# A change to a kernel

A Trainium2 kernel in raw Bass. Each change is traced through the code before it is run; then its result is given, and at the end why.

## The inputs

From the reference program:

~~~python
kernel_name = 'mk_xattn_ffn_d1_seqx_r4_b9a22c'
~~~

The reference program's inputs, by name, type and shape:

~~~text
x: float32 [4, 512, 512]
ctx_1024: float32 [4, 512, 256]
L0_xattn_Wq: float32 [512, 512]
L0_xattn_bq: float32 [512]
L0_xattn_Wk: float32 [256, 512]
L0_xattn_bk: float32 [512]
L0_xattn_Wv: float32 [256, 512]
L0_xattn_bv: float32 [512]
L0_xattn_Wkv_dca: float32 [256, 1024]
L0_xattn_bkv_dca: float32 [1024]
L0_xattn_qn_w: float32 [32]
L0_xattn_qn_b: float32 [32]
L0_xattn_kn_w: float32 [32]
L0_xattn_kn_b: float32 [32]
L0_xattn_kn_dca_w: float32 [32]
L0_xattn_kn_dca_b: float32 [32]
L0_xattn_Wo: float32 [512, 512]
L0_xattn_bo: float32 [512]
L0_ffn_lut: float32 [16]
L0_ffn_gate_idx: int32 [1376, 512]
L0_ffn_up_idx: int32 [1376, 512]
L0_ffn_down_idx: int32 [512, 1376]
~~~

## The kernel

This version passes the check below. Parts that the changes do not touch are left out, as marked.

~~~python
from contextlib import ExitStack
import concourse.bass as bass
from concourse import mybir
F32 = mybir.dt.float32
F16 = mybir.dt.float16
I32 = mybir.dt.int32
ALU = mybir.AluOpType
ACT = mybir.ActivationFunctionType
AX_X = mybir.AxisListType.X
AX_XY = mybir.AxisListType.XY
P = 128
B, S, D = 4, 512, 512
KD = 256
H, HD = 16, 32
DCA = 16
INTER = 1376
NLUT = 16
T = S // P
KQ, KC = D // P, KD // P
G = H * HD // P
# ... lines 21 to 25 left out
IT = -(-INTER // P)
LAST = INTER - (IT - 1) * P
WCOLS = 2 * KQ * INTER + IT * D
NCH = 3 * IT
NJ, NR4 = 4, 4
STAGES, EARLY = 3, 1
QK_SCALE = float(HD) ** -0.5
WS = 256.0
EPS_X, EPS_H = 1e-5, 1e-6
SQ = HD + 1
# ... lines 36 to 39 left out
def gate_up_at(which, i, it):
    return block_at(it) + (which * KQ + i) * (P if it < IT - 1 else LAST)
def down_at(it):
    return block_at(it + 1) - D
# ... lines 44 to 49 left out
PIECES = ([(kind, it, half) for it in range(IT) for kind in ("gate", "up") for half in (0, 1)]
# ... lines 51 to 83 left out
MD = B * DCA
# ... lines 85 to 88 left out
def nth(batch, per, k):
    base, ahead = batch
    return base * per + (ahead * per + k)
# ... lines 92 to 96 left out
    return max(i for i, (kind, tile) in enumerate(units_of(batch)) if kind != "q" or tile <= t) + 1
def xattn_ffn(nc, A, out):
    nc.disable_value_cache = True
    ctx = ExitStack()
    with ctx:
        def sb(name, shape, dt):
            return ctx.enter_context(nc.sbuf_tensor(name, shape, dt))
        wf_hi = sb("wf_hi", [P, WCOLS], F16)
        wf_lo = sb("wf_lo", [P, WCOLS], F16)
# ... lines 106 to 109 left out
        wo = [sb(f"wo{i}", [P, G, D], F16) for i in range(2)]
        b16 = sb("b16", [P, D], F16)
        sel = {n: sb("sel_" + n, [P, P], F16) for n in ("q", "k", "d", "o")}
# ... lines 113 to 163 left out
        xT2 = tiles16(KQ)
# ... lines 165 to 168 left out
        x2 = cut(T * D).rearrange("p (t n) -> p t n", t=T)
        a_h = at[0]
        hT = tiles16(IT)
        ln2 = [arena[:, a_h + i * D:a_h + (i + 1) * D] for i in range(T)]
# ... lines 173 to 177 left out
        sg = [cut(D) for _ in range(2)]
        aT = [[qT[i][:, g, :] for g in range(G)] for i in range(2)]
# ... lines 180 to 188 left out
        x_first = [xs[0], xs[1], x2[:, 0, :], x2[:, 1, :]]
# ... lines 190 to 198 left out
        sum_q = cut(KQ * H).rearrange("p (k h) -> p k h", k=KQ)
# ... lines 200 to 209 left out
        l_idx = [wf_lo[:, i_at + i * 2 * STEP:i_at + (i + 1) * 2 * STEP].bitcast(I32) for i in range(STAGES)]
        l_c = [wf_lo[:, c_at + i * P:c_at + (i + 1) * P].rearrange("p (q k) -> p q k", q=NJ) for i in range(2)]
        l_small = wf_lo[:, c_at + 2 * P:WCOLS].bitcast(F32)
        eye4, eye4b = l_small[:, 0:32], l_small[:, 32:64]
        lut_w, lut_l, l_j = (l_small[:, 64 + 4 * i:68 + 4 * i] for i in range(3))
        lut_h = l_small[:, 76:78].bitcast(F16)
        assert i_at >= 0
# ... lines 217 to 225 stand in the diff
        names = """wq_in0 wq_in1 wq_in2 wq_in3 wk_in wv_in wd_in wo_in bias_in ln_in bv_in lut_in idx_in0 idx_in1 idx_in2
            idx_16 rep_in0 rep_in1
            ident_set eye_set caug_zero ind_set selb_set sel_set pat_set pool_chain dve_chain lut_ready j_set pick_set par_set bvs_set
            wq_sum wq_cent wq_hi wq_lo wk_sum wk_cent wk_hi wk_lo wv_hi wv_lo wd_sum wd_cent wd_hi wd_lo wo_hi wo_lo
            b_sum b_cent b_hi b_lo
            sq_eps oh_set oh_used l_out
            x_in0 x_in1 x_in2 x_in3 ctx_in res_in0 res_in1 res_in2 res_in3 out_stored0 out_stored1 out_stored2 out_stored3
            cT_hi cT_lo cd_in cd_hi cd_lo kd_set vd_in
            stat1 mean1 var1 rstd1 xn1 ps1 hi1 lo1 st1 xt1 stat2 mean2 var2 rstd2 xn2 ps2 hi2 lo2 st2 xt2
            proj_done v_done v_evac sq_set hsum_set hrstd_set qn_set tr_ps tr_hi tr_lo
            S_done max_set extra_set S_exp dca_max sd_set ed_set den_set ln_set shift_set c_hi c_set aug_ps aug_set
            ST_done probs_set pv_done aT_hi aT_lo wo_done x2_set
            gate_done up_done tanh_set gate_used h_set h_hi h_lo down_done down_evac""".split() + [f"idx_out{it}" for it in range(IT)]
        s = {n: ctx.enter_context(nc.semaphore(n)) for n in names}
        heads = lambda a: a.rearrange("p (h d) -> p h d", d=HD)
        rows = lambda it: P if it < IT - 1 else LAST
# ... lines 242 to 245 left out
        def _(sp):
            def load_x(t, src, dst):
                sp.dma_start(dst, src).then_inc(s[f"x_in{t}"], 16)
            flat = A["x"].rearrange("b s n -> (b s n)")
            flat_out = out.rearrange("b s n -> (b s n)")
            tile_of = lambda a, first: a[bass.ds(first, P * D)].rearrange("(p n) -> p n", n=D)
            xaddr = lambda base, ahead, t: base * (S * D) + (ahead * (S * D) + t * (P * D))
            def load_idx(it):
                if it >= STAGES:
                    sp.wait_ge(s["idx_16"], it - STAGES + 1)
                m = rows(it)
                gate_up = A["idx"][:, 0:2 * KQ * INTER].rearrange("p (i n) -> p i n", i=2 * KQ)[:, :, it * P:it * P + m]
                down = A["idx"][:, 2 * KQ * INTER + it * D:2 * KQ * INTER + (it + 1) * D]
                dst = l_idx[it % STAGES]
                sp.dma_start(dst[:, 0:2 * KQ * m].rearrange("p (i n) -> p i n", i=2 * KQ), gate_up).then_inc(s[f"idx_in{it % STAGES}"], 16)
                sp.dma_start(dst[:, 2 * KQ * m:2 * KQ * m + D], down).then_inc(s[f"idx_in{it % STAGES}"], 16)
            def store_idx(it):
                cols = slice(block_at(it), block_at(it + 1))
                sp.wait_ge(s["idx_16"], it + 1)
                sp.dma_start(idx16[:, cols], wf_hi[:, cols]).then_inc(s[f"idx_out{it}"], 16)
                if it + STAGES < IT:
                    load_idx(it + STAGES)
            def load_rep(c):
                lo, hi = CHUNKS[c]
                if c % 3 == 0:
                    sp.wait_ge(s[f"idx_out{c // 3}"], 16)
                if c >= 2:
                    sp.wait_ge(s["oh_set"], NJ * (c - 1))
                src = idx16[:, lo:hi].rearrange("(g k) n -> k g n", g=NR4)
                for r in range(NR4):
                    dst = l_rep[c % 2][r * 32:(r + 1) * 32, 0:NR4 * (hi - lo)].rearrange("p (g n) -> p g n", g=NR4)
                    sp.dma_start(dst, src).then_inc(s[f"rep_in{c % 2}"], 16)
            by_chunk = lambda name: A[name].rearrange("(k p) n -> p k n", p=P)
            load_x(0, tile_of(flat, xaddr(0, 0, 0)), x_first[0])
            for k in range(KQ):
                sp.dma_start(st_q[:, k, :], by_chunk("Wq")[:, k, :]).then_inc(s[f"wq_in{k}"], 16)
# ... lines 282 to 285 left out
            sp.dma_start(st_kv[0].rearrange("p (k n) -> p k n", k=KC), by_chunk("Wk")).then_inc(s["wk_in"], 16)
            sp.dma_start(st_kv[1].rearrange("p (k n) -> p k n", k=KC), by_chunk("Wv")).then_inc(s["wv_in"], 16)
            sp.dma_start(ctx_first.rearrange("p (k n) -> p k n", k=KC),
                         A["ctxT"][0].rearrange("(k p) n -> p k n", p=P)).then_inc(s["ctx_in"], 16)
            sp.dma_start(st_d, by_chunk("Wkv_dca")).then_inc(s["wd_in"], 16)
# ... lines 291 to 293 left out
            for i, name in enumerate(("qn_w", "qn_b", "kn_w", "kn_b", "kn_dca_w", "kn_dca_b")):
                sp.dma_start(st_ln[:, i, :], row(name, 0, HD).to_broadcast([P, HD])).then_inc(s["ln_in"], 16)
            sp.dma_start(bvm, A["bv"]).then_inc(s["bv_in"], 16)
            sp.dma_start(bvd, A["bvd"]).then_inc(s["bv_in"], 16)
# ... lines 298 to 303 left out
            sp.wait_ge(s["wd_lo"], 1)
            sp.dma_start(st_o.rearrange("p (k n) -> p k n", k=G), by_chunk("Wo")).then_inc(s["wo_in"], 16)
            def turn(kind, t, bt):
                st, dst = (x_st, xT) if kind == 1 else (x2_st, xT2)
                sp.wait_ge(s[f"hi{kind}"], nth(bt, T, t + 1))
                sp.dma_start_transpose(dst[0][:, :, t * P:(t + 1) * P], st[0][t]).then_inc(s[f"xt{kind}"], 16)
                sp.wait_ge(s[f"st{kind}"], nth((bt[0], bt[1] - 1) if kind == 1 else bt, T, t + 1))
                sp.dma_start_transpose(dst[1][:, :, t * P:(t + 1) * P], st[1][t]).then_inc(s[f"xt{kind}"], 16)
            def dca_values(bt):
                sp.wait_ge(s["v_evac"], nth_value(bt, len(values_of(bt))))
                b = sum(bt)
                sp.dma_start(v_sb[0:DCA, 0, :], vd[b * DCA:(b + 1) * DCA, :]).then_inc(s["vd_in"], 16)
            next_x = {4: (0, 1), 21: (2,), 24: (3,)}
            turn_x = {21: 0, 24: 1, 27: 2, 30: 3}
            for c in range(2, NCH):
# ... lines 319 to 325 left out
                for t in next_x.get(c, ()):
                    if t < 2:
                        sp.wait_ge(s["ps1"], T)
# ... lines 329 to 331 left out
            def load_residual(t, src):
                sp.dma_start(x2[:, t, :], src[:, t, :]).then_inc(s[f"res_in{t}"], 16)
            sp.wait_ge(s["oh_used"], NJ * NCH)
# ... lines 335 to 337 left out
            def load_context(b, done):
                sp.wait_ge(s["pv_done"], done)
                sp.dma_start(ctx_raw.rearrange("p (k n) -> p k n", k=KC),
                             A["ctxT"][bass.ds(b, 1)].rearrange("a (k p) n -> p (a k) n", p=P)).then_inc(s["ctx_in"], 16)
            load_context(1, G * T)
            def store(f, t):
                dst = tile_of(flat_out, (xaddr(f, 0, t)))
                sp.wait_ge(s["down_evac"], (f * T + (t + 1)))
                sp.dma_start(dst, x2[:, t, :]).then_inc(s[f"out_stored{t}"], 16)
            def replace(f, t, src):
                store(f, t)
                sp.wait_ge(s[f"out_stored{t}"], f * 16 + 16)
                load_residual(t, src)
            for b in range(B - 2):
                src = [tile_of(flat, (xaddr(b, 2, t))) for t in range(T)]
                res = residual_row((b + 1))
                for t in range(T):
                    turn(2, t, (b, 0))
# ... lines 356 to 359 left out
                for t in range(T):
                    turn(1, t, (b, 2))
# ... lines 362 to 365 left out
                for t in range(2, T):
                    replace(b, t, res)
                load_context((b + 2), (b * (G * T) + 2 * G * T))
            last = residual_row(B - 1)
            for t in range(T):
                turn(2, t, (B - 2, 0))
# ... lines 372 to 381 stand in the diff
            turns = [0]
            def take_wait():
                turns[0] = turns[0] % 4 + 1
                pool.tensor_tensor(idle[:, turns[0]:turns[0] + 1], mhalf[:, 0:1], mhalf[:, 0:1], ALU.mult)
            def link(ins):
                n[0] += 1
# ... lines 388 to 398 left out
            for i in range(2):
                last = pool.memset(sqs[i][:, :, HD:SQ], EPS_H * WS * WS)
            last.then_inc(s["sq_eps"], 1)
            pool.wait_ge(s["ident_set"], 2)
            pool.tensor_tensor(eye4, ident[:, 0:32], ident[:, 32:64], ALU.add).then_inc(s["eye_set"], 1)
            link(pool.memset(sel["o"][0:64, :], 0.0))
            link(pool.memset(sel["o"][64:P, :], 1.0 / 32))
            pool.memset(caug[:, :, :, :, :, :].rearrange("p t j e w c -> p (t j e w c)"), 0.0).then_inc(s["caug_zero"], 1)
            def selectors():
                pool.wait_ge(s["selb_set"], 1)
                pick = lambda i, n: sel_b[:, i:i + 1].to_broadcast([P, n])
                pool.tensor_scalar(sel["q"][:, :], pick(0, P), 1.0 / 8, 0.0, ALU.mult, ALU.add)
                pool.tensor_scalar(sel["k"][:, :], pick(1, P), 1.0 / 8, 0.0, ALU.mult, ALU.add)
                pool.tensor_scalar(sel["d"][:, 0:MD], pick(2, MD), 1.0 / 8, 0.0, ALU.mult, ALU.add).then_inc(s["sel_set"], 1)
                link(pool.tensor_tensor(eye4b, ident[:, 64:96], ident[:, 96:128], ALU.add))
                pool.tensor_tensor(eye4, eye4, eye4b, ALU.add).then_inc(s["eye_set"], 1)
                pool.wait_ge(s["eye_set"], 2)
            def convert(it):
# ... lines 417 to 422 left out
                pool.tensor_copy(wf_hi[:, lo:hi], l_idx[it % STAGES][:, 0:hi - lo]).then_inc(s["idx_16"], 1)
            def lookup_constants():
# ... lines 425 to 430 left out
                pool.tensor_tensor(l_c[1], eyes, lut_l.unsqueeze(2).to_broadcast([P, NJ, 32]), ALU.mult).then_inc(s["lut_ready"], 1)
# ... lines 432 to 436 left out
            def split_h(f, it):
                m = rows(it)
                pool.wait_ge(s["h_set"], nth(f, IT, it + 1))
                take_wait()
                pool.tensor_scalar(hT[0][0:m, it, :], sg[it % 2][0:m, :], 1.0, 0.0, ALU.mult, ALU.add).then_inc(s["h_hi"], 1)
                pool.wait_ge(s["h_hi"], nth(f, IT, it + 1))
                pool.tensor_tensor(hT[1][0:m, it, :], sg[it % 2][0:m, :], hT[0][0:m, it, :], ALU.subtract).then_inc(s["h_lo"], 1)
            def norm(kind, t, bt):
                i = t % 2
                pool.wait_ge(s[f"var{kind}"], nth(bt, T, t + 1))
                pool.tensor_tensor(xrstd[:, kind - 1, i:i + 1], xvar[:, kind - 1, i:i + 1], mhalf[:, 0:1],
                                   ALU.pow).then_inc(s[f"rstd{kind}"], 1)
            def dca_keys(bt):
# ... lines 450 to 453 left out
                cols = slice(sum(bt) * DCA, (sum(bt) + 1) * DCA)
                for i in range(2):
                    pool.tensor_copy(kT[i][:, :, 0:DCA], kd[i][:, :, cols]).then_inc(s["kd_set"], 1)
            def tail(b):
                for t in range(T):
                    norm(2, t, b)
# ... lines 460 to 498 left out
            norm(1, 2, (0, 0))
            norm(1, 3, (0, 0))
            def prepare(slot):
                if S_ONE <= slot < S_ONE + IT - 2:
                    convert(2 + slot - S_ONE)
            core((0, 0), nothing, prepare, (0, 1), None)
            def ffn_of(f):
                def between(slot):
                    for it in range(IT):
# ... lines 508 to 510 left out
            for b in range(B - 2):
                core((b, 1), nothing, ffn_of((b, 0)), (b, 2), (b, 0))
            core((B - 1, 0), nothing, ffn_of((B - 2, 0)), None, (B - 2, 0))
            tail((B - 1, 0))
            for it in range(IT):
                split_h((B - 1, 0), it)
        @block.scalar
        def _(act):
            for half in range(2):
                for at_row, n_, name in ((0, 8, "bq"), (8, 8, "bk"), (16, 16, "bkv_dca")):
                    act.dma_start(st_b[half * 32 + at_row:half * 32 + at_row + n_, :], row(name, 0, D).to_broadcast([n_, D])).then_inc(s["bias_in"], 16)
            act.dma_start(st_b[64:P, :], row("bo", 0, D).to_broadcast([64, D])).then_inc(s["bias_in"], 16)
            def lookup_out(c):
                lo, hi = CHUNKS[c]
                act.wait_ge(s["oh_used"], NJ * (c + 1))
                if lo < i_at <= hi - 1 or (c == 0 and i_at == 0):
                    act.wait_ge(s["idx_16"], IT)
                act.activation(wf_hi[:, lo:hi], ps[:, FB, 0:hi - lo], ACT.Copy)
                act.activation(wf_lo[:, lo:hi], ps[:, FB + 1, 0:hi - lo], ACT.Copy).then_inc(s["l_out"], 1)
            def tanh(f, it):
                m = rows(it)
# ... lines 532 to 538 stand in the diff
                               ps[:, bank, :].rearrange("p (k s) -> p k s", k=KQ), ACT.Copy).then_inc(s[f"hi{kind}"], 1)
            def stage(kind, t, bt):
                act.wait_ge(s[f"xn{kind}"], nth(bt, T, t + 1))
                src, st = (xs[t % 2], x_st) if kind == 1 else (ln2[t], x2_st)
                act.activation(st[0][t], src, ACT.Copy).then_inc(s[f"hi{kind}"], 1)
            def context_hi(bt, raw):
                act.wait_ge(s["ctx_in"], nth(bt, 16, 16))
                act.activation(cT[0].rearrange("p k s -> p (k s)"), raw, ACT.Copy).then_inc(s["cT_hi"], 1)
            def square(a, u, first):
# ... lines 548 to 551 left out
                act.activation(sqs[u % 2][0:n_, :, 0:HD], heads(ps[0:n_, proj_bank(u, first), :]), ACT.Square,
                               scale=float(HD) ** -0.5).then_inc(s["sq_set"], 1)
            def core(a, between, nxt, prev):
                units, keys = units_of(a), values_of(a)
                def values(i):
                    kind, t = keys[i]
                    act.wait_ge(s["v_done"], nth_value(a, i + 1))
                    n_, dst = (MD, vd[0:MD, :]) if kind == "d" else (P, v_sb[:, t, :])
                    act.activation(dst, ps[0:n_, VB + i % 2, :], ACT.Copy, scale=1.0 / WS).then_inc(s["v_evac"], 1)
                def rescale(u):
# ... lines 562 to 565 left out
                    src = ps[:, TB + u % 2, :].rearrange("p (g s) -> p g s", g=G)
                    y = ys[u % 2].rearrange("p (g s) -> p g s", g=G)
                    lo, hi, at_, w = {"q": (0, P, t * P, 0), "k": (0 if t else DCA, P, t * P, 2), "d": (0, MD, 0, 4)}[kind]
                    dst = {"q": qT, "k": kT, "d": kd}[kind][0]
                    act.activation(y[:, :, lo:hi], src[:, :, lo:hi], ACT.Identity, scale=par[:, w:w + 1], bias=par[:, w + 1:w + 2])
                    act.activation(dst[:, :, at_ + lo:at_ + hi], src[:, :, lo:hi], ACT.Identity,
                                   scale=par[:, w:w + 1], bias=par[:, w + 1:w + 2]).then_inc(s["tr_hi"], 1)
# ... lines 573 to 594 left out
                else:
# ... lines 596 to 602 left out
                    act.activation(b16[:, :], st_b, ACT.Copy, scale=WS).then_inc(s["b_hi"], 1)
# ... lines 604 to 607 left out
                    act.activation(fl(wv[0]), st_kv[1], ACT.Copy, scale=WS).then_inc(s["wv_hi"], 1)
# ... lines 609 to 612 left out
                    act.activation(fl(wk[0]), st_kv[0], ACT.Copy, scale=WS).then_inc(s["wk_hi"], 1)
# ... lines 614 to 618 left out
                    act.activation(wd[0][:, :, :], st_d, ACT.Copy, scale=WS).then_inc(s["wd_hi"], 1)
# ... lines 620 to 640 left out
                for m in range(NS):
# ... lines 642 to 646 left out
                    for j in range(2):
# ... lines 648 to 650 left out
                        last = act.activation(sc, sc, ACT.Exp, bias=nmax[:, 0, t, h:h + 1], accum_out=den[:, 0, t, h:h + 1])
# ... lines 652 to 665 left out
                def attn_hi(g):
                    act.wait_ge(s["pv_done"], nth(a, G * T, T * (g + 1)))
                    act.activation(aT[0][g], ps[:, pv_bank(g), :], ACT.Identity, bias=bvs[:, g:g + 1]).then_inc(s["aT_hi"], 1)
                for n_ in range(G * T):
                    for p in range(2):
# ... lines 671 to 674 left out
                        bank = SC + 2 * p
                        act.activation(probs[n_ % 2][:, 2 * p:2 * p + 2, :], ps[:, bank:bank + 2, :], ACT.Exp).then_inc(s["probs_set"], 1)
# ... lines 677 to 682 left out
            def dca_exp(a, t):
                act.wait_ge(s["sd_set"], nth(a, T, t + 1))
                part = sd[:, t * H:(t + 1) * H, :].rearrange("p r k -> p (r k)")
                act.activation(part, part, ACT.Exp).then_inc(s["ed_set"], 1)
            fl = lambda a: a[:, :, :].rearrange("p k n -> p (k n)")
            def query_hi(k):
                act.wait_ge(s["wq_cent"], k + 1)
                act.activation(wq[0][:, k, :], st_q[:, k, :], ACT.Copy, scale=WS).then_inc(s["wq_hi"], 1)
            def prepare(slot):
                if slot in (S_ONE + 4, S_ONE + 6, S_ONE + 8, S_ONE + 10):
                    g = (slot - S_ONE) // 2 - 2
                    act.wait_ge(s["wo_in"], 16)
                    act.activation(wo[0][:, g, :], st_o[:, g * D:(g + 1) * D], ACT.Copy, scale=WS).then_inc(s["wo_hi"], 1)
# ... lines 696 to 706 left out
            for b in range(B - 2):
                core((b, 1), ffn_of((b, 0)), (b, 2), (b, 0))
            core((B - 1, 0), ffn_of((B - 2, 0)), None, (B - 2, 0))
            for t in range(T):
                turn(2, t, LB2[t])
            for it in range(IT):
                tanh((B - 1, 0), it)
        @block.vector
        def _(dve):
# ... lines 716 to 729 left out
                for q in range(NJ):
                    if c:
                        dve.wait_ge(s["oh_used"], NJ * (c - 1) + q + 1)
                    dve.tensor_scalar(l_oh[q][:, 0:n_], l_rep[c % 2][:, 0:n_], l_j[:, q:q + 1], None, ALU.is_equal)\
                       .then_inc(s["oh_set"], 1)
            def use_gate(f, it):
# ... lines 736 to 754 stand in the diff
                    dve.wait_ge(s[f"x_in{t}"], nth(bt, 16, 16))
                else:
                    dve.wait_ge(s["x2_set"], nth(bt, T, t + 1))
                if t >= 2:
                    dve.wait_ge(s[f"xn{kind}"], nth(bt, T, t - 1))
                dve.bn_stats(stat[:, kk, i, :], src).then_inc(s[f"stat{kind}"], 1)
                dve.wait_ge(s[f"stat{kind}"], nth(bt, T, t + 1))
                take_wait()
                dve.bn_aggr(mv[:, kk, i, :], stat[:, kk, i, :]).then_inc(s[f"mean{kind}"], 1)
                dve.wait_ge(s[f"mean{kind}"], nth(bt, T, t + 1))
                dve.tensor_scalar(xvar[:, kk, i:i + 1], mv[:, kk, i, 1:2], EPS_X, None, ALU.add).then_inc(s[f"var{kind}"], 1)
            def standardise(kind, t, bt, src, dst):
                i, kk = t % 2, kind - 1
                dve.wait_ge(s[f"rstd{kind}"], nth(bt, T, t + 1))
                dve.tensor_scalar(dst, src, mv[:, kk, i, 0:1], xrstd[:, kk, i:i + 1], ALU.subtract, ALU.mult)\
                   .then_inc(s[f"xn{kind}"], 1)
            def norm(kind, t, bt):
                src, dst = (xs[t % 2], xs[t % 2]) if kind == 1 else (x2[:, t, :], ln2[t])
                moments(kind, t, bt, src)
                standardise(kind, t, bt, src, dst)
            def stage(kind, t, bt):
                staged = (bt[0], bt[1] - 1) if kind == 1 else bt
                dve.wait_ge(s[f"hi{kind}"], nth(bt, T, t + 1))
                src, st = (xs[t % 2], x_st) if kind == 1 else (ln2[t], x2_st)
                dve.tensor_tensor(st[1][t], src, st[0][t], ALU.subtract).then_inc(s[f"st{kind}"], 1)
            def turn(kind, t, bt, bank):
                dve.wait_ge(s[f"hi{kind}"], nth(bt, T, t + 1))
                cols = slice(t * P, (t + 1) * P)
                x_ = xT if kind == 1 else xT2
                dve.tensor_tensor(x_[1][:, :, cols], ps[:, bank, :].rearrange("p (k s) -> p k s", k=KQ),
                                  x_[0][:, :, cols], ALU.subtract).then_inc(s[f"lo{kind}"], 1)
            def residual(t, bt):
                dve.wait_ge(s[f"res_in{t}"], nth(bt, 16, 16))
                dve.wait_ge(s["wo_done"], nth(bt, T, t + 1))
                dve.scalar_tensor_tensor(out=x2[:, t, :], in0=ps[:, VB + t % 2, :], scalar=1.0 / WS, in1=x2[:, t, :],
                                         op0=ALU.mult, op1=ALU.add).then_inc(s["x2_set"], 1)
            def context_lo(bt, raw):
                fc = lambda a_: a_.rearrange("p k s -> p (k s)")
# ... lines 793 to 801 stand in the diff
                dve.wait_ge(s["sq_set"], nth_unit(a, u + 1))
                if u >= 2:
                    dve.wait_ge(s["hrstd_set"], nth_unit(a, u - 1))
                dve.tensor_reduce(hvar[0:n_, i, :], sqs[i][0:n_], AX_X, ALU.add).then_inc(s["hsum_set"], 1)
            def normalise(a, u, first):
                n_ = MD if units_of(a)[u][0] == "d" else P
# ... lines 808 to 810 left out
                dve.tensor_tensor(heads(qn[u % 2][0:n_, :]), heads(ps[0:n_, proj_bank(u, first), :]),
                                  hrstd[0:n_, u % 2, :].unsqueeze(2).to_broadcast([n_, H, HD]), ALU.mult).then_inc(s["qn_set"], 1)
            def core(a, between, nxt, prev):
                units = units_of(a)
                def low_half(u):
                    kind, t = units[u]
                    lo, hi, at_ = {"q": (0, P, t * P), "k": (0 if t else DCA, P, t * P), "d": (0, MD, 0)}[kind]
                    dst = {"q": qT, "k": kT, "d": kd}[kind]
                    cols = slice(at_ + lo, at_ + hi)
                    dve.wait_ge(s["tr_hi"], nth_unit(a, u + 1))
                    dve.tensor_tensor(dst[1][:, :, cols], ys[u % 2].rearrange("p (g s) -> p g s", g=G)[:, :, lo:hi], dst[0][:, :, cols],
                                      ALU.subtract).then_inc(s["tr_lo"], 1)
                dca = lambda t: sd[:, t * H:(t + 1) * H, :]
                def dca_top(t):
                    if prev is None:
                        dve.wait_ge(s["extra_set"], (t + 1) * H // 2)
                    elif t < T - 1:
# ... lines 828 to 831 left out
                def dca_shift(t):
                    dve.wait_ge(s["dca_max"], nth(a, T, t + 1))
                    dve.tensor_tensor(dca(t), dca(t), nmax[:, 1, t, :].unsqueeze(2).to_broadcast([P, H, DCA]), ALU.add).then_inc(s["sd_set"], 1)
                def dca_sum(t):
                    dve.wait_ge(s["ed_set"], nth(a, T, t + 1))
                    dve.tensor_reduce(den[:, 1, t, :], dca(t), AX_X, ALU.add).then_inc(s["den_set"], 1)
# ... lines 838 to 965 left out
                for w in range(2):
                    last = dve.tensor_tensor(caug[:, :, :, 0:G, w, 0], by_row(nmax, w), by_row(den, w), ALU.subtract)
# ... lines 968 to 970 left out
                for w in range(2):
                    last = dve.tensor_tensor(caug[:, :, :, 0:G, w, 1], by_row(shift, w), caug[:, :, :, 0:G, w, 0], ALU.subtract)
# ... lines 973 to 995 left out
            for r in range(NR4):
                for q in range(NJ):
                    last = dve.memset(l_j[r * 32:(r + 1) * 32, q:q + 1], float(NJ * r + q))
# ... lines 999 to 1005 left out
            def query_sums(k):
                dve.wait_ge(s[f"wq_in{k}"], 16)
                dve.tensor_reduce(sum_q[:, k, :], heads(st_q[:, k, :]), AX_X, ALU.add).then_inc(s["wq_sum"], 1)
            def query_centre(k):
                dve.wait_ge(s["wq_sum"], k + 1)
                dve.scalar_tensor_tensor(out=heads(st_q[:, k, :]), in0=spread(sum_q[:, k, :]), scalar=-1.0 / HD, in1=heads(st_q[:, k, :]),
                                         op0=ALU.mult, op1=ALU.add).then_inc(s["wq_cent"], 1)
# ... lines 1013 to 1015 left out
            def bias_sums():
                dve.wait_ge(s["bias_in"], 16 * 7)
                dve.tensor_reduce(sum_b[0:64, :], heads(st_b[0:64, :]), AX_X, ALU.add).then_inc(s["b_sum"], 1)
            def bias_centre():
                dve.wait_ge(s["b_sum"], 1)
                dve.scalar_tensor_tensor(out=heads(st_b[0:64, :]), in0=spread(sum_b[0:64, :]), scalar=-1.0 / HD, in1=heads(st_b[0:64, :]),
                                         op0=ALU.mult, op1=ALU.add).then_inc(s["b_cent"], 1)
            def bias_low():
                dve.wait_ge(s["b_hi"], 1)
                for lo in (32, 96):
                    rows_ = slice(lo, lo + 32)
                    low(b16[rows_, :], st_b[rows_, :], b16[rows_, :]).then_inc(s["b_lo"], 1)
            key = st_kv[0].rearrange("p (h d) -> p h d", d=HD)
            def key_sums():
                dve.wait_ge(s["wk_in"], 16)
                dve.tensor_reduce(sum_k, key, AX_X, ALU.add).then_inc(s["wk_sum"], 1)
            def key_centre():
                dve.wait_ge(s["wk_sum"], 1)
                dve.scalar_tensor_tensor(out=key, in0=spread(sum_k), scalar=-1.0 / HD, in1=key, op0=ALU.mult, op1=ALU.add).then_inc(s["wk_cent"], 1)
# ... lines 1035 to 1041 left out
            def extra_sums():
                dve.wait_ge(s["wd_in"], 16)
                dve.tensor_reduce(sum_d, dk, AX_X, ALU.add).then_inc(s["wd_sum"], 1)
            def extra_centre():
                dve.wait_ge(s["wd_sum"], 1)
                for k in range(KC):
                    last = dve.scalar_tensor_tensor(out=dk[:, k], in0=spread(sum_d[:, k, :]), scalar=-1.0 / HD, in1=dk[:, k],
                                                    op0=ALU.mult, op1=ALU.add)
                last.then_inc(s["wd_cent"], 1)
# ... lines 1051 to 1057 left out
            def parameters():
                dve.wait_ge(s["ln_in"], 16 * len(PARAMS))
                dve.wait_ge(s["eye_set"], 2)
                dve.tensor_tensor(sel_ln, st_ln, eye4.unsqueeze(1).to_broadcast([P, len(PARAMS), HD]), ALU.mult).then_inc(s["pick_set"], 1)
                dve.wait_ge(s["pick_set"], 1)
                link(dve.tensor_reduce(par[:, :], sel_ln, AX_X, ALU.add))
                dve.tensor_scalar(par[:, 0:2], par[:, 0:2], QK_SCALE, None, ALU.mult).then_inc(s["par_set"], 1)
            def value_bias():
                dve.wait_ge(s["bv_in"], 32)
                dve.tensor_tensor(bvs[:, :], bvm, bvd, ALU.add).then_inc(s["bvs_set"], 1)
                dve.wait_ge(s["caug_zero"], 1)
            def prepare(slot):
                if slot in (S_SHIFT, S_SHIFT + 1):
                    dve.wait_ge(s["wo_hi"], G)
                    for g in (0, 1) if slot == S_SHIFT else (2, 3):
                        low(wo[1][:, g, :], st_o[:, g * D:(g + 1) * D], wo[0][:, g, :]).then_inc(s["wo_lo"], 1)
# ... lines 1074 to 1076 left out
            def ffn_of(f):
                def between(slot):
                    for it in range(IT):
# ... lines 1080 to 1082 left out
                            use_up(f, it)
                    for t in range(T):
                        if EVAC_AT[t] == slot:
                            use_down(f, t)
                return between
            for b in range(B - 2):
# ... lines 1089 to 1101 stand in the diff
            def product(dst, terms, first=True, stop=True):
                todo = []
                for lhs, rhs in terms:
                    if isinstance(lhs, list):
                        todo += [(lhs[0], rhs[0]), (lhs[0], rhs[1]), (lhs[1], rhs[0])]
                    else:
                        todo.append((lhs, rhs))
                for i, (l, r) in enumerate(todo):
# ... lines 1110 to 1116 stand in the diff
                    lo, hi = DOWN_PARTS[part]
# ... lines 1118 to 1130 stand in the diff
                    if hi == IT:
                        last.then_inc(s["down_done"], 1)
                    return
# ... lines 1134 to 1149 stand in the diff
                    last.then_inc(s[done], 1)
            def look_up(c):
                lo, hi = CHUNKS[c]
                w = hi - lo
                pe.wait_ge(*((s["l_out"], c) if c else (s["lut_ready"], 1)))
                for q in range(NJ):
                    pe.wait_ge(s["oh_set"], NJ * c + q + 1)
                    for a_ in range(2):
                        for g in range(NR4):
                            last = pe.matmul(ps[g * 32:(g + 1) * 32, FB + a_, 0:w], l_c[a_][:, q, :], l_oh[q][:, g * w:(g + 1) * w],
                                             start=(q == 0), stop=(q == NJ - 1), tile_position=(0, g * 32))
                    last.then_inc(s["oh_used"], 1)
            def turn(kind, t, bt, bank, src):
                pe.wait_ge(s[f"xn{kind}"], nth(bt, T, t + 1))
                for k in range(KQ):
                    last = pe.transpose(ps[:, bank, k * P:(k + 1) * P], src[:, k * P:(k + 1) * P], ident[:, :])
                last.then_inc(s[f"ps{kind}"], 1)
            def tail(b):
                pe.wait_ge(s["aT_lo"], nth(b, G, G))
                for t in range(T):
                    if t >= 2:
                        pe.wait_ge(s["x2_set"], nth(b, T, t - 1))
# ... lines 1172 to 1177 stand in the diff
                def project(u):
                    kind, t = units[u]
                    cols = slice(t * P, (t + 1) * P)
                    bank = proj_bank(u, prev is None)
                    if bank_free[u]:
                        pe.wait_ge(s["qn_set"], nth_unit(a, bank_free[u]))
                    elif prev is not None and u >= 2:
                        if nth(prev, T, 0):
                            pe.wait_ge(s["down_evac"], nth(prev, T, 0))
                    elif prev is not None:
                        pe.wait_ge(s["aT_lo"], nth(prev, G, G - 1 + u))
                    if kind == "q":
                        pe.wait_ge(*((s["lo1"], t + 1) if prev is None else (s["xt1"], nth(a, 32 * T, 0))))
                        for i in range(KQ):
                            if prev is None and u == 0:
                                pe.wait_ge(s["wq_lo"], i + 1)
                            product(ps[:, bank, :], [(both(lambda a_: xT[a_][:, i, cols]), both(lambda a_: wq[a_][:, i, :]))], i == 0, False)
# ... lines 1195 to 1197 left out
                        product(ps[:, bank, :], [(sel["q"][:, :], b16[:, :])], False, True).then_inc(s["proj_done"], 1)
# ... lines 1199 to 1204 left out
                    if kind == "d":
# ... lines 1206 to 1208 left out
                        keys = [(both(lambda a_: cd[a_][:, i, :]), both(lambda a_: wd[a_][:, i, 0:D])) for i in range(KC)]
# ... lines 1210 to 1214 left out
                    product(ps[0:n_, bank, :], keys).then_inc(s["proj_done"], 1)
                def project_values(i_):
                    kind, t = values[i_]
                    cols = slice(t * P, (t + 1) * P)
                    if i_ >= 2:
                        pe.wait_ge(s["v_evac"], nth_value(a, i_ - 1))
                    elif prev is not None:
                        pe.wait_ge(s["x2_set"], nth(prev, T, 3 + i_))
# ... lines 1223 to 1235 left out
                    product(ps[0:MD if kind == "d" else P, VB + i_ % 2, :], vals).then_inc(s["v_done"], 1)
                def turn_heads(u):
# ... lines 1238 to 1241 left out
                    for g in range(G):
                        last = pe.transpose(ps[:, TB + u % 2, g * P:g * P + n_], qn[u % 2][0:n_, g * P:(g + 1) * P], ident[0:n_, 0:n_])
                    last.then_inc(s["tr_ps"], 1)
# ... lines 1245 to 1281 left out
                def scores(m):
                    t, g = divmod(m // 2, G)
                    cols = slice(t * P, (t + 1) * P)
# ... lines 1285 to 1290 left out
                    for k, (x_, y_) in enumerate(((0, 0), (0, 1), (1, 0))):
                        for j in range(HG):
                            last = pe.matmul(ps[:, pair_bank(m + j // 2) + j % 2, :], qT[x_][of_head(j), g, cols], kT[y_][of_head(j), g, :],
                                             start=(k == 0), stop=(k == 2))
                            if k == 2 and j % 2:
                                last.then_inc(s["S_done"], 1)
# ... lines 1297 to 1305 left out
                for t in range(T):
                    last = pe.transpose(ps16(XB)[:, t * P:(t + 1) * P], caug[:, t].rearrange("p j e w c -> p (j e w c)"), ident_h[:, :])
                last.then_inc(s["aug_ps"], 1)
                between(S_SHIFT + 1)
                def scores_t(n_):
                    g, kt = divmod(n_, T)
                    cols = slice(kt * P, (kt + 1) * P)
# ... lines 1313 to 1321 left out
                    for j in range(HG):
                        last = pe.matmul(ps[:, SC + j, :], patT[of_head(j), min(kt, 1), g, :], caugT[of_head(j), :], start=False, stop=True)
                        if j % 2:
                            last.then_inc(s["ST_done"], 1)
                def weigh_values(n_):
# ... lines 1327 to 1330 left out
                    if kt == 0 and g >= 2:
                        pe.wait_ge(s["aT_lo"], nth(a, G, g - 1))
                    for j in range(HG):
                        h = g * HG + j
                        last = pe.matmul(ps[j * HD:(j + 1) * HD, pv_bank(g), :], v_sb[:, kt, h * HD:(h + 1) * HD], probs[n_ % 2][:, j, :],
                                         start=(kt == 0), stop=(kt == T - 1), tile_position=(0, j * HD))
                    last.then_inc(s["pv_done"], 1)
# ... lines 1338 to 1344 left out
            for t in range(2):
                turn(1, t, (0, 0), LB0[t], x_first[t])
# ... lines 1347 to 1355 left out
            pe.wait_ge(s["wo_lo"], G)
            def ffn_of(f):
                def between(slot):
                    for piece in pieces_in(slot):
                        ffn(f, piece)
                return between
# ... lines 1362 to 1372 stand in the diff
    from concourse.bass_utils import run_bass_kernel_spmd
    nc = bacc.Bacc("TRN2", target_bir_lowering=False, num_devices=1)
    src = {k.replace("L0_xattn_", "").replace("L0_ffn_", ""): np.asarray(v) for k, v in inputs.items()}
    arrays, args = {}, {}
    def give(name, a):
        a = np.ascontiguousarray(a)
# ... lines 1379 to 1391 left out
    gate = src["gate_idx"].T.reshape(KQ, P, INTER).transpose(1, 0, 2).reshape(P, KQ * INTER)
    up = src["up_idx"].T.reshape(KQ, P, INTER).transpose(1, 0, 2).reshape(P, KQ * INTER)
    down = np.pad(src["down_idx"].T, ((0, IT * P - INTER), (0, 0))).reshape(IT, P, D).transpose(1, 0, 2).reshape(P, IT * D)
    give("idx", np.concatenate([gate, up, down], axis=1))
    out = nc.dram_tensor("out", (B, S, D), F32, kind="ExternalOutput").ap()
# ... lines 1397 to 1399 left out
~~~

## The check

Each version is built for the chip and then run in the instruction-level simulator with its race detector on. The run must end, and the outputs must be finite and agree with the reference within bounds. A version can fail by a data race, a semaphore race, a deadlock, NaN or inf, wrong values, a read of memory that it has not written, or a refusal by the build. The simulator fills memory that was never written with NaN and refuses most reads of bytes that still belong to an earlier tile.

## Change 1, to the kernel above

~~~diff
--- before.py
+++ after.py
@@ -217,9 +217,14 @@
         ps = ctx.enter_context(nc.psum_tensor("ps", [P, 8, 512], F32))
         SC, VB, TB, AB, FB = 0, 0, 2, 4, 6
         XB = AB + 1
-        LB2 = (TB, TB + 1, FB, FB + 1)
+        LB2 = (TB, TB + 1, TB, TB + 1)
         LB0 = (VB, VB + 1, FB + 1, FB + 1)
         ps16 = lambda bank: ps[:, bank, :].bitcast(F16)
+        final = lambda f: sum(f) == B - 1
+        ffn_bank = lambda f, it: AB if final(f) and it % 2 else FB
+        down_bank = lambda f, t: (AB, XB, FB)[t] if final(f) else FB + t % 2
+        HALVES = (slice(0, D // 2), slice(D // 2, D))
+        LAST_BANKS = (FB + 1, VB)
         pair_bank = lambda m: (VB, AB, TB)[m % 3]
         pv_bank = lambda g: (XB, AB)[g % 2]
         proj_bank = lambda u, first: AB + (BANKS_0 if first else BANKS)[u]
@@ -372,10 +377,15 @@
             dca_values((B - 1, 0))
             for t in range(T):
                 replace(B - 2, t, last)
-            for t in range(T):
+            for t in range(T - 1):
                 store(B - 1, t)
-            for t in range(T):
+            end = tile_of(flat_out, xaddr(B - 1, 0, T - 1))
+            for i, part in enumerate(HALVES):
+                sp.wait_ge(s["down_evac"], B * T + i)
+                sp.dma_start(end[:, part], x2[:, T - 1, part]).then_inc(s[f"out_stored{T - 1}"], 16)
+            for t in range(T - 1):
                 sp.wait_ge(s[f"out_stored{t}"], 16 * B)
+            sp.wait_ge(s[f"out_stored{T - 1}"], 16 * (B + 1))
         @block.gpsimd
         def _(pool):
             n = [0]
@@ -532,7 +542,7 @@
                 act.wait_ge(s["gate_done"], nth(f, IT, it + 1))
                 if it >= 2:
                     act.wait_ge(s["h_lo"], nth(f, IT, it - 1))
-                act.activation(sg[it % 2][0:m, :], ps[0:m, FB, :], ACT.Tanh, scale=0.5 / WS).then_inc(s["tanh_set"], 1)
+                act.activation(sg[it % 2][0:m, :], ps[0:m, ffn_bank(f, it), :], ACT.Tanh, scale=0.5 / WS).then_inc(s["tanh_set"], 1)
             def turn(kind, t, bank):
                 act.wait_ge(s[f"ps{kind}"], t + 1)
                 act.activation((xT if kind == 1 else xT2)[0][:, :, t * P:(t + 1) * P],
@@ -736,19 +746,24 @@
                 m = rows(it)
                 g = sg[it % 2][0:m, :]
                 dve.wait_ge(s["tanh_set"], nth(f, IT, it + 1))
-                dve.scalar_tensor_tensor(out=g, in0=g, scalar=1.0, in1=ps[0:m, FB, :], op0=ALU.add, op1=ALU.mult)\
+                dve.scalar_tensor_tensor(out=g, in0=g, scalar=1.0, in1=ps[0:m, ffn_bank(f, it), :], op0=ALU.add, op1=ALU.mult)\
                     .then_inc(s["gate_used"], 1)
             def use_up(f, it):
                 m = rows(it)
                 g = sg[it % 2][0:m, :]
                 dve.wait_ge(s["gate_used"], nth(f, IT, it + 1))
                 dve.wait_ge(s["up_done"], nth(f, IT, it + 1))
-                dve.scalar_tensor_tensor(out=g, in0=g, scalar=0.5 / (WS * WS), in1=ps[0:m, FB + 1, :], op0=ALU.mult,
+                dve.scalar_tensor_tensor(out=g, in0=g, scalar=0.5 / (WS * WS), in1=ps[0:m, ffn_bank(f, it) + 1, :], op0=ALU.mult,
                                          op1=ALU.mult).then_inc(s["h_set"], 1)
             def use_down(f, t):
                 dve.wait_ge(s["down_done"], nth(f, T, t + 1))
-                dve.scalar_tensor_tensor(out=x2[:, t, :], in0=ps[:, FB + t % 2, :], scalar=1.0 / WS, in1=x2[:, t, :],
+                dve.scalar_tensor_tensor(out=x2[:, t, :], in0=ps[:, down_bank(f, t), :], scalar=1.0 / WS, in1=x2[:, t, :],
                                          op0=ALU.mult, op1=ALU.add).then_inc(s["down_evac"], 1)
+            def use_last_down(f):
+                for i, (bank, part) in enumerate(zip(LAST_BANKS, HALVES)):
+                    dve.wait_ge(s["down_done"], nth(f, T, T + i))
+                    dve.scalar_tensor_tensor(out=x2[:, T - 1, part], in0=ps[:, bank, part], scalar=1.0 / WS,
+                                             in1=x2[:, T - 1, part], op0=ALU.mult, op1=ALU.add).then_inc(s["down_evac"], 1)
             def moments(kind, t, bt, src):
                 i, kk = t % 2, kind - 1
                 if kind == 1:
@@ -793,9 +808,23 @@
                 dve.wait_ge(s["cT_hi"], nth(bt, 1, 1))
                 dve.tensor_tensor(fc(cT[1]), raw, fc(cT[0]), ALU.subtract).then_inc(s["cT_lo"], 1)
             def tail(b):
-                for t in range(T):
-                    residual(t, b)
-                    norm(2, t, b)
+                rows_of = lambda t: x2[:, t, :]
+                residual(0, b)
+                moments(2, 0, b, rows_of(0))
+                standardise(2, 0, b, rows_of(0), ln2[0])
+                residual(1, b)
+                moments(2, 1, b, rows_of(1))
+                residual(2, b)
+                standardise(2, 1, b, rows_of(1), ln2[1])
+                moments(2, 2, b, rows_of(2))
+                turn(2, 0, b, LB2[0])
+                turn(2, 1, b, LB2[1])
+                standardise(2, 2, b, rows_of(2), ln2[2])
+                residual(3, b)
+                moments(2, 3, b, rows_of(3))
+                turn(2, 2, b, LB2[2])
+                standardise(2, 3, b, rows_of(3), ln2[3])
+                turn(2, 3, b, LB2[3])
             def variance(a, u):
                 i = u % 2
                 n_ = MD if units_of(a)[u][0] == "d" else P
@@ -1089,13 +1118,12 @@
                 core((b, 1), ffn_of((b, 0)), (b, 2), (b, 0))
             core((B - 1, 0), ffn_of((B - 2, 0)), None, (B - 2, 0))
             tail((B - 1, 0))
-            for t in range(T):
-                turn(2, t, (B - 1, 0), LB2[t])
             for it in range(IT):
                 use_gate((B - 1, 0), it)
                 use_up((B - 1, 0), it)
-            for t in range(T):
+            for t in range(T - 1):
                 use_down((B - 1, 0), t)
+            use_last_down((B - 1, 0))
         @block.tensor
         def _(pe):
             pe.wait_ge(s["ident_set"], 3)
@@ -1110,7 +1138,7 @@
                     last = pe.matmul(dst, l, r, start=(first and i == 0), stop=(stop and i == len(todo) - 1))
                 return last
             both = lambda f: [f(0), f(1)]
-            def ffn(f, piece, last_batch=False):
+            def ffn(f, piece):
                 wf = (wf_hi, wf_lo)
                 kind, a, part = piece
                 if kind == "down":
@@ -1118,13 +1146,15 @@
                     if a == 0:
                         pe.wait_ge(s["h_lo"], nth(f, IT, hi))
                     if part == 0:
-                        if a == 0:
+                        if final(f):
+                            pe.wait_ge(s["h_set" if a % 2 else "gate_used"], nth(f, IT, IT - (a < 2)))
+                        elif a == 0:
                             pe.wait_ge(s["gate_used"], nth(f, IT, IT))
                         elif a == 1:
                             pe.wait_ge(s["h_set"], nth(f, IT, IT))
                         else:
                             pe.wait_ge(s["down_evac"], nth(f, T, a - 1))
-                    last = product(ps[:, FB + a % 2, :],
+                    last = product(ps[:, down_bank(f, a), :],
                                    [(both(lambda a_: hT[a_][0:rows(i), i, a * P:(a + 1) * P]),
                                      both(lambda a_: wf[a_][0:rows(i), down_at(i):down_at(i) + D])) for i in range(lo, hi)],
                                    lo == 0, hi == IT)
@@ -1134,16 +1164,13 @@
                 m = rows(a)
                 o, used, done = (0, "gate_used", "gate_done") if kind == "gate" else (1, "h_set", "up_done")
                 if a == 0 and kind == "gate" and part == 0:
-                    if last_batch:
-                        pe.wait_ge(s["lo2"], T)
-                    else:
-                        pe.wait_ge(s["xt2"], nth(f, 32 * T, 32 * T))
+                    pe.wait_ge(s["xt2"], nth(f, 32 * T, 32 * T))
                 if part == 0:
                     if a:
-                        pe.wait_ge(s[used], nth(f, IT, a))
-                    elif not last_batch:
+                        pe.wait_ge(s[used], nth(f, IT, a - 1 if final(f) else a))
+                    else:
                         pe.wait_ge(s["qn_set"], nth_unit((f[0], f[1] + 1), 3 + o))
-                last = product(ps[0:m, FB + o, :],
+                last = product(ps[0:m, ffn_bank(f, a) + o, :],
                                [(both(lambda a_: wf[a_][:, gate_up_at(o, i, a):gate_up_at(o, i, a) + m]),
                                  both(lambda a_: xT2[a_][:, i, :])) for i in range(2 * part, 2 * part + 2)], part == 0, part == 1)
                 if part:
@@ -1172,6 +1199,36 @@
                     product(ps[:, VB + t % 2, :],
                             [(both(lambda a_: aT[a_][g][:, t * P:(t + 1) * P]), both(lambda a_: wo[a_][:, g, :])) for g in range(G)]
                             + [(sel["o"][:, :], b16[:, :])]).then_inc(s["wo_done"], 1)
+            def last_out(f, t):
+                cols = slice(t * P, (t + 1) * P)
+                head_rows = lambda g: (both(lambda a_: aT[a_][g][:, cols]), both(lambda a_: wo[a_][:, g, :]))
+                dst = ps[:, VB + t % 2, :]
+                if t >= 2:
+                    pe.wait_ge(s["x2_set"], nth(f, T, t - 1))
+                elif t == 0:
+                    pe.wait_ge(s["aT_lo"], nth(f, G, G - 1))
+                product(dst, [(sel["o"][:, :], b16[:, :])] + [head_rows(g) for g in range(G - 1)], True, False)
+                if t == 0:
+                    pe.wait_ge(s["aT_lo"], nth(f, G, G))
+                product(dst, [head_rows(G - 1)], False, True).then_inc(s["wo_done"], 1)
+            def last_half(f, kind, it, half):
+                o, done = (0, "gate_done") if kind == "gate" else (1, "up_done")
+                if kind == "gate" and it == 0:
+                    pe.wait_ge(s["lo2"], T // 2 * (half + 1))
+                m, cols = rows(it), HALVES[half]
+                wf = (wf_hi, wf_lo)
+                last = product(ps[0:m, ffn_bank(f, it) + o, cols],
+                               [(both(lambda a_: wf[a_][:, gate_up_at(o, i, it):gate_up_at(o, i, it) + m]),
+                                 both(lambda a_: xT2[a_][:, i, cols])) for i in range(KQ)])
+                if half:
+                    last.then_inc(s[done], 1)
+            def last_down(f):
+                wf = (wf_hi, wf_lo)
+                pe.wait_ge(s["h_set"], nth(f, IT, IT))
+                for bank, cols in zip(LAST_BANKS, HALVES):
+                    product(ps[:, bank, cols],
+                            [(both(lambda a_: hT[a_][0:rows(i), i, (T - 1) * P:T * P]),
+                              both(lambda a_: wf[a_][0:rows(i), down_at(i):down_at(i) + D][:, cols])) for i in range(IT)]).then_inc(s["down_done"], 1)
             def core(a, between, nxt, prev):
                 units, values = units_of(a), values_of(a)
                 bank_free = BANK_FREE_0 if prev is None else BANK_FREE
@@ -1362,11 +1419,30 @@
             for b in range(B - 2):
                 core((b, 1), ffn_of((b, 0)), (b, 2), (b, 0))
             core((B - 1, 0), ffn_of((B - 2, 0)), None, (B - 2, 0))
-            tail((B - 1, 0))
-            for t in range(T):
-                turn(2, t, (B - 1, 0), LB2[t], ln2[t])
-            for piece in PIECES:
-                ffn((B - 1, 0), piece, True)
+            end = (B - 1, 0)
+            def turn_last(t):
+                if t >= 2:
+                    pe.wait_ge(s["lo2"], t - 1)
+                turn(2, t, end, LB2[t], ln2[t])
+            last_out(end, 0)
+            last_out(end, 1)
+            last_out(end, 2)
+            turn_last(0)
+            turn_last(1)
+            last_out(end, 3)
+            turn_last(2)
+            last_half(end, "gate", 0, 0)
+            last_half(end, "up", 0, 0)
+            turn_last(3)
+            last_half(end, "gate", 1, 0)
+            last_half(end, "up", 1, 0)
+            for it in range(2):
+                last_half(end, "gate", it, 1)
+                last_half(end, "up", it, 1)
+            for kind, a, part in PIECES:
+                if kind != "down" and a >= 2 or kind == "down" and a < T - 1:
+                    ffn(end, (kind, a, part))
+            last_down(end)
 def kernel(**inputs):
     import numpy as np
     import concourse.bacc as bacc
~~~

### Trace

1. Hunks in order.
- Names: `LB2` becomes banks (2,3,2,3). New: `final`, `ffn_bank`, `down_bank`, `HALVES`, `LAST_BANKS` = (7,0).
- sync: the last tile is stored in two halves on `out_stored3`, and the end waits change.
- scalar: `tanh` reads `ffn_bank`.
- vector: `use_gate`, `use_up` and `use_down` read the new banks, `use_last_down` is new, `tail` is reordered with `turn` inside, and the end sequence changes.
- tensor, `ffn`: new waits and banks, `last_batch` removed.
- tensor, new functions: `last_out`, `last_half`, `last_down`, `turn_last`, and a new closing sequence.

2. Constants. VB=0, TB=2, AB=4, XB=5, FB=6, T=4, G=4, IT=11 (1376 = 10·128 + 96), B=4. `final(f)` holds only for (3,0). The others, (0,0), (1,0) and (2,0), keep FB and FB+t%2. For the final batch, even `it` has gate 6 and up 7; odd `it` has gate 4 and up 5.

3. Non-final `ffn`. `if a == 0 ... xt2` was already their branch, and `else: qn_set` equals the old `elif not last_batch`. For gate/up the final batch calls `ffn` only with a>=2, so neither wait arises there. Unchanged for earlier batches.

4. Can the first output projections overwrite live banks? The old start was `aT_lo` ≥ 16; `last_out(end,0)` waits for 15, then writes bank 0. Banks 0..3 held `scores_t` results, read by the exp that increments `probs_set`. The last `weigh_values` consumes `probs[n_ % 2]` of those exps and stands earlier on the in-order TensorE queue. Its waits are in lines left out (1327-1330), so this rests on that consumption. Heads g=0..2 of `aT` are covered by 15, and g=3 is read only after `aT_lo` ≥ 16. The first product starts with the bias, start=True and stop=False; the second has first=False. One accumulation group, correctly flagged.

5. Tail by hand, looking for a cycle.
- PE `last_out` 0, 1 write banks 0, 1. `last_out(2)` waits `x2_set` ≥ 12+1, met by `residual(0)`, the reader of bank 0.
- DVE: residual 0, moments 0, standardise 0, residual 1, moments 1, residual 2 (`wo_done` 15), standardise 1, moments 2.
- PE `turn_last(0)` and `turn_last(1)` need `xn2` 13 and 14, both given before DVE reaches its `turn(2,0)`. ScalarE `turn` then gives `hi2`.
- PE `last_out(3)` needs `x2_set` 14: given. `turn_last(2)` needs `lo2` ≥ 1 and `xn2` 15; DVE gives these by turn 0 and standardise 2.
- DVE residual 3 needs `wo_done` 16: PE has it ahead of `turn_last(2)`. DVE `turn(2,2)` needs `hi2` 15: available.
- PE `last_half(gate,0,0)` needs `lo2` ≥ 2, `turn_last(3)` needs `xn2` 16, which follows DVE turn 2. Then DVE turn 3 makes `lo2` 4. No cycle.

6. Statistics slots. `moments(2,2)` rewrites slot 0: it waits `xn2` 13, so standardise 0 has read it, and that itself waited for GpSimd's `rstd2` 13, so `xvar` is free too. `moments(2,3)` waits `xn2` 14 for slot 1. Moments 1 before residual 2 uses slot 1 while slot 0 is finished. Closed.

7. Banks 2 and 3 now serve two transposes each. `turn_last(2)` waits `lo2` ≥ 1, the DVE read of bank 2, and DVE's turn waited `hi2`, the ScalarE read. `turn_last(3)` waits 2 likewise for bank 3. `lo2` is incremented by the printed `turn` only, so the plain counts fit.

8. `last_half`. Half 0 reads `xT2` columns 0:256, tiles 0 and 1, under `lo2` ≥ 2; half 1 reads 256:512 under 4. ScalarE and DVE write tiles 2 and 3 meanwhile, disjoint bytes. Does half 1's start flag destroy half 0 in the same bank? The Trainium skill's PSUM page says the flag clears bits over the bank, not data; half 0 has finished accumulating, so its data stay. `gate_done` rises to 34 and 35 only in half 1, in `it` order, as does `up_done`; a>=2 brings them to 44.

9. Are banks 4..7 free then? Banks 6, 7 were last read by `use_down` of batch 2 in the DVE core, ahead of the tail whose `lo2` PE awaits; VectorE is strict FIFO. Banks 5 and 4 held pv g=2 and g=3, released by `aT_lo` 16 in `last_out(0)`.

10. Ping-pong. Gate a=2 in bank 6 waits `gate_used` ≥ 33+1, the use of it=0; up a=2 in bank 7 waits `h_set` 34. Gate a=3 in bank 4 waits 35. Last, a=10 in bank 6 waits 42, the use of it=8. `tanh` reads precede `gate_used` by `tanh_set`. Each wait names the right predecessor.

11. Down. a=0 in bank 4 waits `gate_used` ≥ 43 (it=9); a=1 in bank 5 waits `h_set` 43 (it=9 up); a=2 in bank 6 waits `gate_used` 44 (it=10). `hT` is covered by `h_lo` with `hi` in a=0. The `PIECES` tail is not printed; old bank sharing fits t-major order.

12. `last_down` waits `h_set` 44: bank 7's last read. Bank 0's last reader is residual 2, whose `x2_set` is awaited by moments 2, leading to `xn2` 15, awaited by PE. Products lie in one bank each, 256 columns. `down_done`: 13, 14, 15, then 16, 17; `use_last_down` waits 12+4 and 12+5. DVE reads bank 7 while PE writes bank 0, distinct banks.

13. `hT` starts at `a_h`, as does `ln2`. Could `split_h` overwrite `ln2` early? It needs `h_set` 34, after gate 0 half 1, after `lo2` ≥ 4, after all transposes. Safe.

14. Stores. `down_evac` is 15, then 16, 17; sync waits B*T+i = 16, 17. `out_stored3` holds 48 from three replaces, plus 32 gives 80 = 16·5. Others reach 64. Both DMAs share the semaphore, but the only wait is for the full sum. The DVE write of columns 256:512 is disjoint from the first store.

15. Would an earlier batch meet the new DVE `tail`, with its `turn`? The printed call is only `tail((B - 1, 0))`; much of `core` is left out, so no fault is asserted. Removing the later DVE `turn` loop loses no wait, since it moved into `tail`.

16. Forecast: a pass. The riskiest access is the early FFN start in halves beside `turn_last(3)`; it is closed by `pe.wait_ge(s["lo2"], T // 2 * (half + 1))`. The unseen parts of `core` are the remaining risk.

Verdict before the run: it passes the check (chance of passing: 85 in 100).

### Result

The version passed the check.

## Why change 1 passed

A near version failed with a data race:

~~~text
PsumBankConflict: PSUM bank conflict (core 0): DVE READ(ps) and the earlier PE WRITE(ps) both use PSUM bank 7, partitions 0-31, and nothing orders them: the earlier instruction is PE instruction #5573 and engine DVE is only synchronized with PE instructions through #5553.
Prior Instruction I-10698 :  PE Matmult out=[dt.float32@ps_set+3840:[[4096, 128], [1, 256]]] in=[dt.float16@wf_lo_set+10496:[[16640, 128], [1, 256]], dt.float16@arena_set+41920:[[52224, 128], [1, 128]]] start_tensor_calc=False stop_tensor_calc=False tile_size=(128, 128) tile_position=(0, 0) 
[cut]
~~~

From that version to this one:

~~~diff
--- before.py
+++ after.py
@@ -223,6 +223,7 @@
         final = lambda f: sum(f) == B - 1
         ffn_bank = lambda f, it: AB if final(f) and it % 2 else FB
-        down_bank = lambda f, t: (AB, XB, FB, FB + 1)[t] if final(f) else FB + t % 2
+        down_bank = lambda f, t: (AB, XB, FB)[t] if final(f) else FB + t % 2
         HALVES = (slice(0, D // 2), slice(D // 2, D))
+        LAST_BANKS = (FB + 1, VB)
         pair_bank = lambda m: (VB, AB, TB)[m % 3]
         pv_bank = lambda g: (XB, AB)[g % 2]
@@ -760,7 +761,7 @@
                                          op0=ALU.mult, op1=ALU.add).then_inc(s["down_evac"], 1)
             def use_last_down(f):
-                for i, part in enumerate(HALVES):
+                for i, (bank, part) in enumerate(zip(LAST_BANKS, HALVES)):
                     dve.wait_ge(s["down_done"], nth(f, T, T + i))
-                    dve.scalar_tensor_tensor(out=x2[:, T - 1, part], in0=ps[:, down_bank(f, T - 1), part], scalar=1.0 / WS,
+                    dve.scalar_tensor_tensor(out=x2[:, T - 1, part], in0=ps[:, bank, part], scalar=1.0 / WS,
                                              in1=x2[:, T - 1, part], op0=ALU.mult, op1=ALU.add).then_inc(s["down_evac"], 1)
             def moments(kind, t, bt, src):
@@ -1225,6 +1226,6 @@
                 wf = (wf_hi, wf_lo)
                 pe.wait_ge(s["h_set"], nth(f, IT, IT))
-                for cols in HALVES:
-                    product(ps[:, down_bank(f, T - 1), cols],
+                for bank, cols in zip(LAST_BANKS, HALVES):
+                    product(ps[:, bank, cols],
                             [(both(lambda a_: hT[a_][0:rows(i), i, (T - 1) * P:T * P]),
                               both(lambda a_: wf[a_][0:rows(i), down_at(i):down_at(i) + D][:, cols])) for i in range(IT)]).then_inc(s["down_done"], 1)
~~~

The easiest place to break was the split last down projection. Once the first half is done, VectorE reads it while TensorE is already computing the second. `LAST_BANKS = (FB + 1, VB)` keeps this right: half 0 lies in bank 7 and half 1 in bank 0.

The near version put both halves in `down_bank(f, T - 1)`, bank 7. Its message shows a TensorE write at `ps_set+3840`, which is 7·512 + 256: columns 256:512 of bank 7. VectorE was synchronised only through PE #5553, and the write is #5573. The cut message does not print the reading instruction. It is likely `use_last_down` with i = 0, which waits for `down_done` 16 and so covers only half 0.

Disjoint columns do not help. The rule, from the message and the PSUM skill page, is that two engines must be ordered per bank and 32-partition quadrant.

Using the two banks is safe. Bank 7's previous reader is `use_up` of it = 10, covered by `pe.wait_ge(s["h_set"], nth(f, IT, IT))`, 44. Bank 0's is `residual(2, b)`. VectorE's `moments(2, 2, ...)` waits for `x2_set` 15 and leads to `xn2` 15, which TensorE awaits in `turn(2, 2)`. The passing run is simulator only; the chip is not run.

The trace in hindsight. The forecast was right. Step 12 decided it: `down_done` 16 and 17 against banks 7 and 0, "distinct banks", is exactly what the near version lacked. Recounted and correct: `aT_lo` 15 and 16, `gate_used` 34 to 44, the `down_evac` waits 16 and 17, and `out_stored3` 48 + 32 = 80. Step 4 leaned on left-out waits of `weigh_values`, step 11 guessed the order of the `PIECES` tail, and step 15 left open the unseen parts of `core`. The pass shows that none of these made the check fail. Step 12 named the hazard only in its last sentence, while step 16 ranked the early half-width start with `turn_last(3)` as riskier; the passing run includes that start, and no printed failure concerns it.

To carry over. When one product is split by columns so that VectorE can read the first part while TensorE computes the second, check that the parts lie in different PSUM banks, and that each bank's previous reader is awaited; disjoint columns are not enough.
